# A change to a kernel

A Trainium2 kernel in raw Bass. Each change is traced through the code before it is run; then its result is given, and at the end why.

## The inputs

From the reference program:

~~~python
kernel_name = 'mk_seq_postln_d1_jaxref_r8_ae1b4d'
_drawn_inputs = setup_inputs
def setup_inputs(seed: int=0):
    np.random.seed(seed)
    _w = jnp.asarray
    def _L0_attn_setup():
        import jax, jax.numpy as jnp
        import numpy as np
        D_MODEL = 256
        H = 16
        D_K = D_MODEL // H
        key = jax.random.key(seed)
        ks = jax.random.split(key, 9)
        b, n, d = (2, 256, D_MODEL)
        s = 1.0 / np.sqrt(d)
        return {'x': jax.random.normal(ks[0], (b, n, d), jnp.float32), 'Wq': jax.random.normal(ks[1], (d, d), jnp.float32) * s, 'bq': jax.random.normal(ks[2], (d,), jnp.float32) * 0.01, 'Wk': jax.random.normal(ks[3], (d, d), jnp.float32) * s, 'bk': jax.random.normal(ks[4], (d,), jnp.float32) * 0.01, 'Wv': jax.random.normal(ks[5], (d, d), jnp.float32) * s, 'bv': jax.random.normal(ks[6], (d,), jnp.float32) * 0.01, 'Wo': jax.random.normal(ks[7], (d, d), jnp.float32) * s, 'bo': jax.random.normal(ks[8], (d,), jnp.float32) * 0.01}
    _L0_attn_in = _L0_attn_setup()
    def _L0_ffn_setup():
        import jax, jax.numpy as jnp
        import numpy as np
        B, S, H = (1, 128, 256)
        F = 128
        E = 16
        K = 2
        NS = 1
        ROUTE_SCALE = 1.0
        key = jax.random.key(seed)
        ks = jax.random.split(key, 8)
        def w(k, shape, fan_in):
            return jax.random.normal(k, shape, jnp.float32) * fan_in ** (-0.5)
        return {'hidden_states': jax.random.normal(ks[0], (B, S, H), jnp.float32), 'gate_w': w(ks[1], (H, E), H), 'expert_bias': jnp.zeros((E,), jnp.float32), 'shared_gate_w': w(ks[2], (H, F * NS), H), 'shared_up_w': w(ks[3], (H, F * NS), H), 'shared_down_w': w(ks[4], (F * NS, H), F * NS), 'experts_gate_up': w(ks[5], (E, H, 2 * F), H), 'experts_down': w(ks[6], (E, F, H), F)}
    _L0_ffn_in = _L0_ffn_setup()
    _d = {'L0_attn_x': _L0_attn_in['x'], 'L0_attn_Wq': _L0_attn_in['Wq'], 'L0_attn_bq': _L0_attn_in['bq'], 'L0_attn_Wk': _L0_attn_in['Wk'], 'L0_attn_bk': _L0_attn_in['bk'], 'L0_attn_Wv': _L0_attn_in['Wv'], 'L0_attn_bv': _L0_attn_in['bv'], 'L0_attn_Wo': _L0_attn_in['Wo'], 'L0_attn_bo': _L0_attn_in['bo'], 'L0_ffn_gate_w': _L0_ffn_in['gate_w'], 'L0_ffn_expert_bias': _L0_ffn_in['expert_bias'], 'L0_ffn_shared_gate_w': _L0_ffn_in['shared_gate_w'], 'L0_ffn_shared_up_w': _L0_ffn_in['shared_up_w'], 'L0_ffn_shared_down_w': _L0_ffn_in['shared_down_w'], 'L0_ffn_experts_gate_up': _L0_ffn_in['experts_gate_up'], 'L0_ffn_experts_down': _L0_ffn_in['experts_down']}
    _x0 = _d['L0_attn_x']
    _d['L0_attn_x'] = jax.random.normal(jax.random.fold_in(jax.random.key(seed), 1), (4, 1024, 256), dtype=_x0.dtype)
    del _x0
    return _d
def setup_inputs(seed=0):
    import zlib
    import numpy as np
    out = dict(_drawn_inputs(seed))
    spreads = {'L0_ffn_expert_bias': (0.0, 0.1)}
    factors = {'L0_attn_bq': 8.0, 'L0_attn_bk': 8.0}
    for name, (base, spread) in spreads.items():
        noise = np.random.default_rng([zlib.crc32(name.encode()), seed]).standard_normal(out[name].shape)
        drawn = base * np.exp(spread * noise) if base else spread * noise
        out[name] = jnp.asarray(drawn.astype(out[name].dtype))
    for name, factor in factors.items():
        out[name] = (out[name] * factor).astype(out[name].dtype)
    return out
~~~

## The kernel

This version passes the check below. Parts that the changes do not touch are left out, as marked.

~~~python
from contextlib import ExitStack
import numpy as np
import concourse.bass as bass
from concourse import mybir
F32 = mybir.dt.float32
BF16 = mybir.dt.bfloat16
I32 = mybir.dt.int32
U32 = mybir.dt.uint32
ALU = mybir.AluOpType
ACT = mybir.ActivationFunctionType
AX = mybir.AxisListType
CONSTANTS = 6
P = 128
B, N, D = 4, 1024, 256
H, DK = 16, 16
DC = D // P
# ... lines 17 to 22 left out
CT = CH // P
NT = N // P
TILES = B * NT
E, F, TOPK = 16, 128, 2
# ... lines 27 to 78 left out
def present(item, first, last):
    if last:
        return item in (("turn_max", 1, 0), ("turn_out", 1, 0), ("turn_out", 0, 0))
    return not (first and item == ("turn_out", 1, 0))
def ring_before(item, first, last, second=False):
    at = RING_USERS.index(item) - len(RING)
    while at >= 0:
        if present(RING_USERS[at], first, last):
# ... lines 87 to 99 left out
    slot = (c - (2 * B - EARLY_CHUNKS)) * 6 + g
    if slot < 0:
        return []
    per = len(EARLY) / (6 * EARLY_CHUNKS)
    return list(range(round(slot * per), round((slot + 1) * per)))
SECTIONS = 2
CHUNKS = B * HALVES
SEC_CHUNKS = CHUNKS // SECTIONS
SEC_TILES = TILES // SECTIONS
SEC_BLOCKS = SEC_TILES * TOPK + E
SEC_PAIRS = SEC_BLOCKS // 2
SEC_ROWS = SEC_BLOCKS * P
# ... lines 112 to 121 stand in the diff
    eng.wait_ge(sem, value)
def wait_apart(eng, sem, value, waited):
    eng.wait_ge(sem, value)
    eng.sem_inc(waited, 1)
def staggered(eng, stages, count, base=0, turns=None, until=None, beside=None):
    lag = max(b for b, _ in stages)
    def turn(t, k2, r):
        for behind, stage in stages:
            if isinstance(t, int) and not base <= t - behind < base + count:
                continue
            stage(t - behind, k2 + (r - behind) // 2, (r - behind) % 2)
    low, high = turns or (base, base + count + lag)
    start = max(base + lag + 2, low)
    start += start % 2
    end = min(base + count, high, until or high) // 2 * 2
    if start >= end:
        start = end = high
    for t in range(low, start):
        turn(t, t // 2, t % 2)
    if start < end:
        with eng.Fori(start // 2, end // 2) as j:
            turn(2 * j, j, 0)
            turn(2 * j + 1, j, 1)
    for t in range(end, high):
        turn(t, t // 2, t % 2)
        if beside is not None:
            beside(t)
def build(nc, x, xT, Wq, bq, Wk, bk, Wv, bv, Wo, bo, gate_w, expert_bias, sg_w, su_w, sd_w, gu_w, down_w, out):
    with ExitStack() as ctx:
# ... lines 151 to 156 left out
        qk_parts = dram("qk_parts", (2, 3, B * D, N), BF16)
        y_sorted = [dram(f"y_sorted{g}", (SEC_ROWS, ROW), F32) for g in range(SECTIONS)]
        z_back = dram("z_back", (TRASH + TRASHES * P, D), F32)
        ps = ctx.enter_context(nc.psum_tensor("ps", [P, 8, CH], F32))
        wqk = sb("wqk", [P, 2, DC, D], F32)
        wv = sb("wv", [P, DC, D], F32)
        wo = sb("wo", [P, DC, D], F32)
        bqk = sb("bqk", [P, 2, DC], F32)
        bv_all = sb("bv_all", [P, D], F32)
        bo_all = sb("bo_all", [P, D], F32)
# ... lines 167 to 170 left out
        wsd = sb("wsd", [P, D], F32)
        wgu = sb("wgu", [P, E, DC, 2 * F], F32)
        wdn = sb("wdn", [P, E, D], F32)
# ... lines 174 to 184 left out
        y_all = y_rows_all[:, :, 0:D]
        y_ids = y_rows_all[:, :, D:ROW].bitcast(I32)
        a_all = sb("a_all", [P, STEPS, NT, GW], F32)
        sh_all = a_all[:, :, :, :].rearrange("p a b c -> p (a b c)").rearrange("p (t d) -> p t d", d=D)
# ... lines 189 to 192 left out
        def piece(at, *dims):
            n = int(np.prod(dims))
            v = work[:, at:at + n]
            if len(dims) == 2:
                v = v.rearrange("p (a b) -> p a b", b=dims[1])
            if len(dims) == 3:
                v = v.rearrange("p (a b c) -> p a b c", b=dims[1], c=dims[2])
            return v
# ... lines 201 to 206 left out
        dve_waited = sem("dve_waited")
# ... lines 208 to 269 left out
        def max_parts(dve, i, qc):
# ... lines 271 to 281 left out
            dve.tensor_tensor(m_rest[:, tiles, :], m_neg[:, tiles, :], m_parts[:, tiles, 0, :],
                              ALU.subtract).then_inc(m_step, 1)
# ... lines 284 to 286 left out
            dve.tensor_tensor(m_parts[:, tiles, 2, :], m_rest[:, tiles, :], m_parts[:, tiles, 1, :],
                              ALU.subtract).then_inc(m_ready[qc], 1)
# ... lines 289 to 293 left out
        with ExitStack() as c1:
            xt = [piece(1024 * i, DC, CH) for i in range(2)]
            rest = [piece(2048 + 512 * t, CH) for t in range(4)]
            parts = [piece(4096 + 768 * t, 768).bitcast(BF16).rearrange("p (r t) -> p r t", r=3) for t in range(4)]
# ... lines 298 to 310 left out
            def _(sp):
# ... lines 312 to 314 left out
                def store(c, b, half):
                    for t in range(4):
                        sp.wait_ge(lo_ready, c * 4 + t + 1)
                        sp.dma_start(
                            qk_parts[t // 2, :, bass.ds(b * D + (t % 2) * P, P), half * CH:(half + 1) * CH]
                            .rearrange("r p t -> p r t"), parts[t]).then_inc(stored[t], 16)
                staggered(sp, [(0, load), (1, store)], CHUNKS, turns=(0, 4))
# ... lines 322 to 324 left out
                staggered(sp, [(0, load), (1, store)], CHUNKS, turns=(4, 8))
                load_stacks(sp, 1, 1)
                load_max(sp, 0, 0, 0)
                store(CHUNKS - 1, B - 1, 1)
# ... lines 329 to 331 left out
            def _(pool):
# ... lines 333 to 353 left out
                def low(c, b, half):
                    for t in range(4):
                        pool.wait_ge(mid_ready, c * 4 + t + 1)
                        pool.tensor_tensor(parts[t][:, 2, :], rest[t], parts[t][:, 1, :],
                                           ALU.subtract).then_inc(lo_ready, 1)
                staggered(pool, [(0, low)], CHUNKS)
# ... lines 360 to 363 left out
            def _(act):
                for i, (w, bias) in enumerate(((Wq, bq), (Wk, bk))):
                    act.dma_start(wqk[:, i], w.rearrange("(c p) n -> p c n", p=P)).then_inc(wqk_loaded[i], 16)
                    act.dma_start(bqk[:, i], bias).then_inc(bqk_loaded, 16)
                act.dma_start(wv[:, :, :], Wv.rearrange("(c p) n -> p c n", p=P)).then_inc(wv_loaded, 16)
                act.dma_start(bv_all[:, :], bv.partition_broadcast(P)).then_inc(bv_loaded, 16)
                act.dma_start(bo_all[:, :], bo.partition_broadcast(P)).then_inc(big_loaded, 16)
# ... lines 371 to 378 left out
                def high(c, t):
                    act.wait_ge(proj_ready[t], c + 1)
                    wait_count(act, stored[t], 16 * c)
                    act.activation(parts[t][:, 0, :], ps[:, t, :], ACT.Identity,
                                   bias=bqk[:, t // 2, t % 2:t % 2 + 1]).then_inc(hi_ready, 1)
# ... lines 384 to 392 left out
                staggered(act, [(0, split)], CHUNKS)
                act.wait_ge(big_loaded, 16 * 8)
            @blk.vector
            def _(dve):
# ... lines 397 to 409 left out
                def take(c, b, half):
                    for t in range(4):
# ... lines 412 to 414 left out
                        dve.scalar_tensor_tensor(rest[t], ps[:, t, :], bqk[:, t // 2, t % 2:t % 2 + 1],
                                                 parts[t][:, 0, :], ALU.add, ALU.subtract)\
                            .then_inc(rest_ready[t], 1)
                    for i in range(2):
                        dve.wait_ge(v_ready[i], c + 1)
                        for j in range(2):
                            tile = half * CT + 2 * i + j
                            ins = dve.tensor_tensor(
                                v_all[:, bass.ds(b * GROUPS, GROUPS), tile, :],
                                ps[:, 4 + i, j * D:(j + 1) * D].rearrange("p (g e) -> p g e", g=GROUPS),
                                bv_all[:, :].rearrange("p (g e) -> p g e", g=GROUPS), ALU.add)
                        ins.then_inc(v_copied[i], 1)
                        if isinstance(c, int):
                            early(c, 4 + i)
                staggered(dve, [(0, take)], CHUNKS, until=CHUNKS - 4)
            @blk.tensor
            def _(pe):
# ... lines 432 to 444 left out
                def project(c, b, half):
# ... lines 446 to 456 left out
                    for i in range(2):
# ... lines 458 to 460 left out
                        for j in range(2):
                            tt = 2 * i + j
                            for h in range(DC):
                                mm = pe.matmul(ps[:, 4 + i, j * D:(j + 1) * D],
# ... lines 465 to 469 left out
                staggered(pe, [(0, project)], CHUNKS, until=CHUNKS - 4)
        with ExitStack() as c2:
            probs = piece(0, PSLOTS * GH, CH)
            blank = wgu[:, :, :, :].rearrange("p e c n -> p (e c n)")[:, GH * N:GH * N + TRASHES * ROW] \
# ... lines 474 to 487 left out
            def _(sp):
# ... lines 489 to 497 left out
                for i in range(1, 14):
                    step(i, i % STACKS)
                    g, fill = divmod(i - 1, FILLS)
                    if g < SECTIONS:
                        sp.dma_start(y_sorted[g][fill * P * TRASHES:(fill + 1) * P * TRASHES, :]
# ... lines 503 to 507 left out
            def _(pool):
# ... lines 509 to 511 left out
                pool.iota(blank[:, :, D:ROW].bitcast(I32), [[P, TRASHES], [0, ROW - D]], base=TRASH,
# ... lines 513 to 537 left out
            def _(act):
                def exp(i, u):
# ... lines 540 to 542 left out
                    for pair in range(2):
                        act.wait_ge(score_ready, 2 * (NU * i + u) + pair + 1)
                        act.activation(probs[:, s + 2 * pair:s + 2 * pair + 2, off:CH],
                                       ps[:, SCORE_BANK + 2 * pair:SCORE_BANK + 2 * pair + 2, off:CH],
                                       ACT.Exp, scale=float(DK) ** -0.5).then_inc(exp_done, 1)
# ... lines 548 to 564 left out
            def _(dve):
                def normalise(i, qc):
# ... lines 567 to 571 left out
                    dve.tensor_tensor(a_all[:, bass.ds(i, 1), qc * CT:(qc + 1) * CT, :]
                                      .rearrange("p a t (h e) -> p (a t) h e", e=DK), o[:, :, :, 0:DK],
                                      recip[:, :, :].unsqueeze(3).broadcast_to((P, CT, GH, DK)), ALU.mult)\
                        .then_inc(a_written, 1)
                def step(i, first=False, last=False):
                    max_parts(dve, i, 1)
                    for item in ORDER:
                        what, n, _ = item
                        if item not in RING_USERS or not present(item, first, last):
# ... lines 581 to 592 left out
                step(STEPS - 1, last=True)
                normalise(STEPS - 1, 1)
            @blk.tensor
            def _(pe):
# ... lines 597 to 620 left out
                def ring_free(i, item, first, last, second=False):
                    before, ago = ring_before(item, first, last, second)
# ... lines 623 to 637 left out
                def step(i, k3, r, first=False, last=False, second=False):
                    pe.wait_ge(vg_ready, i + 1)
                    for item in ORDER:
                        what, n, pair = item
                        if item == ("max", 0, 0) and not last:
# ... lines 643 to 650 left out
                        elif present(item, first, last):
                            ring_free(i, item, first, last, second)
# ... lines 653 to 663 left out
                step(15, 5, 15 % STACKS, last=True)
# ... lines 665 to 669 left out
        chosen = sb("chosen", [P, TOPK, TILES], F32)
        weight = sb("weight", [P, TOPK, TILES], F32)
        row_of = sb("row_of", [P, TOPK, TILES], U32)
        block_expert = sb("block_expert", [P, SECTIONS * SEC_BLOCKS], U32)
        with ExitStack() as c3:
            def small(name, shape, dt=F32):
                return c3.enter_context(nc.sbuf_tensor(name, shape, dt))
            attn = [piece(1024 * r, CT, D) for r in range(2)]
            attnT = [piece(2048 + 1024 * r, DC, CH) for r in range(2)]
            xr = [piece(4096 + 1024 * r, CT, D) for r in range(2)]
            res = [piece(6144 + 1024 * r, CT, D) for r in range(2)]
            yT = [small(f"yT{r}", [P, DC, CH]) for r in range(2)]
            stats = small("stats", [P, CT, 6])
            moments = [small(f"moments{r}", [P, CT, 2]) for r in range(2)]
            rstd = [small(f"rstd{r}", [P, CT]) for r in range(2)]
            enl = small("enl", [P, CT, E])
            biased = small("biased", [P, CT, E])
            top = small("top", [P, CT, 8])
            top_at = small("top_at", [P, CT, 8], U32)
            gact = [wqk[:, r, :, :].rearrange("p c n -> p (c n)") for r in range(2)]
            TE = SEC_TILES * E
# ... lines 691 to 693 left out
            pick = [by_tile(picks_at[:, TE * j:TE * (j + 1)]) for j in range(TOPK)]
            at = 2 * TE
            sorting = small("sorting", [P, at + SEC_BLOCKS + (2 * TOPK + 1) * SEC_TILES])
            run = [by_tile(sorting[:, TE * j:TE * (j + 1)]) for j in range(2)]
            over = piece(4096, SEC_BLOCKS, E)
            before_blk = sorting[:, at:at + SEC_BLOCKS]
            at += SEC_BLOCKS
            row_f, top_s = [sorting[:, at + k * TOPK * SEC_TILES:at + (k + 1) * TOPK * SEC_TILES]
                            .rearrange("p (j t) -> p j t", j=TOPK) for k in range(2)]
            at += 2 * TOPK * SEC_TILES
            sum_s = sorting[:, at:at + SEC_TILES]
            cnt = [bv_all[:, E * j:E * (j + 1)] for j in range(8)]
            cnt_i = [bv_all[:, E * (8 + j):E * (9 + j)].bitcast(I32) for j in range(2)]
            pick_b = small("pick_b", [P, SEC_TILES, E], BF16)
            ys = [piece(2 * ROW * r, 2, ROW) for r in range(2)]
            ysT = [piece(1040 + 512 * r, DC, 2, P) for r in range(2)]
# ... lines 710 to 725 stand in the diff
            attn_ready = sem("attn_ready")
            aT_ready = sem("aT_ready")
            aT_copied = sem("aT_copied")
            wo_ready = sem("wo_ready")
            res_ready = sem("res_ready")
            stats_ready = sem("stats_ready")
            moments_ready = sem("moments_ready")
            rstd_step = sem("rstd_step")
            rstd_ready = sem("rstd_ready")
            y_ready = sem("y_ready")
            y_saved = sem("y_saved")
            yT_saved = sem("yT_saved")
# ... lines 738 to 748 left out
            scattered = [[[sem(f"scattered{g}_{j}_{q}") for q in range(2)] for j in range(TOPK)]
# ... lines 750 to 759 left out
            z_stored = [sem(f"z_stored{r}") for r in range(ZS)]
# ... lines 761 to 769 left out
            gathered = [sem(f"gathered{r}") for r in range(ZSLOTS)]
            first_added = sem("first_added")
            both_added = sem("both_added")
            stats2_ready = sem("stats2_ready")
            moments2_ready = sem("moments2_ready")
            rstd2_step = sem("rstd2_step")
            rstd2_ready = sem("rstd2_ready")
            normed = sem("normed")
            shift_step = sem("shift_step")
            out_ready = sem("out_ready")
            out_stored = [sem(f"out_stored{c}") for c in range(CHUNKS)]
            x_v = x.rearrange("b (t p) d -> p (b t) d", p=P)
            o_v = out.rearrange("b (t p) d -> p (b t) d", p=P)
# ... lines 783 to 792 stand in the diff
            blk = c3.enter_context(nc.Block())
            @blk.sync
            def _(sp):
# ... lines 796 to 805 stand in the diff
                def store(c):
                    sp.wait_ge(out_ready, c + 1)
                    sp.dma_start(o_v[:, c * CT:(c + 1) * CT, :], acc[c]).then_inc(out_stored[c], 16)
                def z_complete(g):
                    for r in range(ZS):
                        sp.wait_ge(z_stored[r], 32 * (g + 1) * SEC_PAIRS // ZS)
                def beside_rows(n):
                    if n == LAST_FROM:
# ... lines 814 to 821 stand in the diff
                        wait_count(sp, home_ready, n - 1)
                        sp.dma_start(ys[r], y_rows[g][:, bass.ds(2 * n - g * SEC_BLOCKS, 2), :])\
                            .then_inc(ys_loaded[r], 16)
                    for j in range(TOPK):
                        for q in range(2):
# ... lines 827 to 845 stand in the diff
                    pool.wait_ge(rstd_step, c + 1)
                    pool.tensor_tensor(rstd[r][:, :], rstd[r][:, :], minus_half[:, :], ALU.pow)\
                        .then_inc(rstd_ready, 1)
                def write_ids(j, low, high):
                    pool.iota(y_ids[:, low:high, :], [[P, high - low], [0, ROW - D]], base=(j * TILES + low) * P,
                              channel_multiplier=1).then_inc(ids_written, 1)
                def scatter(g, i):
                    j, t = divmod(i, SEC_TILES)
                    q, first = divmod(t, SEC_TILES // 2)
                    t += g * SEC_TILES
                    if j == 1 and first == 0:
                        pool.wait_ge(scattered[g][0][q], 16 * SEC_TILES // 2)
                        write_ids(1, t, t + SEC_TILES // 2)
                        pool.wait_ge(ids_written, 2 * g + q + 2)
                    pool.indirect_dma_start(
                        out=y_sorted[g], out_offset=bass.IndirectOffsetOnAxis(ap=row_of[:, j, t:t + 1], axis=0),
                        in_=y_rows_all[:, t, :], in_offset=None).then_inc(scattered[g][j][q], 16)
                def send_home(n):
                    pool.wait_ge(home_ready, n + 1)
                    pool.wait_ge(z_copied, n + 1)
                    for k in range(2):
                        pool.indirect_dma_start(
# ... lines 868 to 887 stand in the diff
                pool.wait_ge(ids_written, 1)
                SCATTERS = TOPK * SEC_TILES
                for g in range(SECTIONS):
                    pool.wait_ge(rows_ready, g + 1)
                    for i in range(SCATTERS if g == 0 else SENT_BEFORE):
# ... lines 893 to 901 stand in the diff
                    second_deviation(c, shifted=True)
            @blk.scalar
            def _(act):
                def gather_heads(c, b, r):
                    wait_count(act, aT_ready, c - 1)
                    act.activation(attn[r].rearrange("p t (g e) -> p t g e", g=GROUPS),
                                   a_all[:, bass.ds(b * GROUPS, GROUPS), r * CT:(r + 1) * CT, :]
                                   .rearrange("p g t e -> p t g e"), ACT.Copy).then_inc(attn_ready, 1)
                def copy_attn(c, b, r):
                    act.wait_ge(aT_ready, c + 1)
                    wait_count(act, wo_ready, 2 * c - 2)
                    act.activation(attnT[r], ps[:, 0:2, :], ACT.Copy).then_inc(aT_copied, 1)
# ... lines 914 to 922 left out
                def exp(c, b, r):
                    act.wait_ge(logit_ready, c + 1)
                    wait_count(act, route_step, RS * (c - 1) + 1)
                    act.activation(enl[:, :, :], ps[:, 6, 0:CT * E].rearrange("p (t e) -> p t e", e=E), ACT.Exp,
                                   scale=-1.0).then_inc(enl_ready, 1)
# ... lines 928 to 941 left out
                def result(n, k2, r):
                    act.wait_ge(z_ready, n + 1)
                    wait_count(act, z_stored[n % ZS], 32 * (n // ZS))
                    act.activation(zs[n % ZS], ps[:, 6 + r, :].rearrange("p (k d) -> p k d", k=2), ACT.Copy)\
                        .then_inc(z_copied, 1)
                def chunk_turns(low, high):
                    staggered(act, [(0, gather_heads), (0, copy_attn), (2, save_y), (2, copy_y), (3, exp)], CHUNKS,
                              turns=(low, high))
                chunk_turns(0, CHUNKS + 1)
                gate(0, 0, 0)
                save_y(CHUNKS - 1, B - 1, 1)
                copy_y(CHUNKS - 1, B - 1, 1)
                gate(1, 0, 1)
                exp(CHUNKS - 2, B - 1, 0)
                exp(CHUNKS - 1, B - 1, 1)
                staggered(act, [(0, gate)], CHUNKS, turns=(2, CHUNKS))
                act.wait_ge(wgu_loaded, 16)
                staggered(act, [(0, turned), (1, silu), (3, result)], PAIRS, until=2)
                for c in range(SEC_CHUNKS, CHUNKS):
# ... lines 961 to 967 stand in the diff
            @blk.vector
            def _(dve):
# ... lines 970 to 977 stand in the diff
                                                xr[r][:, 2 * i:2 * i + 2, :], ALU.add)
                    ins.then_inc(res_ready, 1)
                    dve.wait_ge(res_ready, c + 1)
                    for t in range(CT):
                        dve.bn_stats(stats[:, t, :], res[r][:, t, :]).then_inc(stats_ready, 1)
                    wait_apart(dve, stats_ready, CT * c + CT, dve_waited)
                    for t in range(CT):
                        dve.bn_aggr(moments[r][:, t, :], stats[:, t, :]).then_inc(moments_ready, 1)
                def norm(c, b, r):
                    dve.wait_ge(rstd_ready, c + 1)
                    for t in range(CT):
                        ins = dve.tensor_scalar(res[r][:, t, :], res[r][:, t, :],
                                                moments[r][:, t, 0:1], rstd[r][:, t:t + 1], ALU.subtract, ALU.mult)
                    ins.then_inc(y_ready, 1)
                def route(c, b, r):
                    tiles = bass.ds(c * CT, CT)
                    dve.wait_ge(enl_ready, c + 1)
                    dve.tensor_scalar(biased[:, :, :], enl[:, :, :], 1.0, None, ALU.add).then_inc(route_step, 1)
# ... lines 996 to 998 left out
                    dve.tensor_tensor(biased[:, :, :], scores_all[:, tiles, :],
                                      ebias[:, :].unsqueeze(1).broadcast_to((P, CT, E)), ALU.add)\
                        .then_inc(route_step, 1)
                    wait_apart(dve, route_step, RS * c + 3, dve_waited)
                    for t in range(CT):
                        dve.max(top[:, t, :], biased[:, t, :]).then_inc(route_step, 1)
                    wait_apart(dve, route_step, RS * c + 3 + CT, dve_waited)
# ... lines 1006 to 1008 left out
                    dve.tensor_copy(chosen[:, :, tiles].rearrange("p j t -> p t j"), top_at[:, :, 0:TOPK])\
                        .then_inc(route_step, 1)
                links = [0]
                def link(ins):
                    links[0] += 1
                    ins.then_inc(chain, 1)
                    dve.wait_ge(chain, links[0])
                def tiles_of(g):
                    return slice(g * SEC_TILES, (g + 1) * SEC_TILES)
                def pick_experts(g):
                    dve.wait_ge(route_step, RS * SEC_CHUNKS * (g + 1))
                    for j in range(TOPK):
                        link(dve.tensor_tensor(pick[j], iota_e[:, :].unsqueeze(1).broadcast_to((P, SEC_TILES, E)),
                                               chosen[:, j, tiles_of(g)].unsqueeze(2).broadcast_to((P, SEC_TILES, E)),
                                               ALU.is_equal))
                    dve.tensor_tensor(pick_b[:, :, :], pick[0], pick[1], ALU.add).then_inc(picked, 1)
                def weights(g):
                    prod = run[0]
                    for j in range(TOPK):
                        link(dve.tensor_tensor(prod, pick[j], scores_all[:, tiles_of(g), :], ALU.mult))
                        link(dve.tensor_reduce(top_s[:, j, :], prod, AX.X, ALU.add))
                    link(dve.tensor_tensor(sum_s, top_s[:, 0, :], top_s[:, 1, :], ALU.add))
                    link(dve.tensor_scalar(sum_s, sum_s, 1e-20, None, ALU.add))
                    link(dve.reciprocal(sum_s, sum_s))
                    link(dve.tensor_tensor(weight[:, :, tiles_of(g)], top_s,
                                           sum_s.unsqueeze(1).broadcast_to((P, TOPK, SEC_TILES)), ALU.mult))
                def expert_ends(g):
                    dve.wait_ge(counted, g + 1)
                    link(dve.tensor_copy(run[0], ps[:, COUNT_BANK, SEC_TILES * E:].rearrange("p (t e) -> p t e", e=E)))
                    at, s = 0, 1
                    while s < SEC_TILES:
                        dve.tensor_copy(run[1 - at][:, 0:s, :], run[at][:, 0:s, :]).then_inc(chain, 1)
                        links[0] += 1
                        link(dve.tensor_tensor(run[1 - at][:, s:SEC_TILES, :], run[at][:, s:SEC_TILES, :],
                                               run[at][:, 0:SEC_TILES - s, :], ALU.add))
                        at, s = 1 - at, 2 * s
                    assert at == 0
                    total = run[at][:, SEC_TILES - 1, :]
                    link(dve.tensor_scalar(cnt_i[0], total, float(P - 1), None, ALU.add))
# ... lines 1048 to 1051 left out
                    while s < E:
                        dve.tensor_copy(cnt[a + 1][:, 0:s], cnt[a][:, 0:s]).then_inc(chain, 1)
                        links[0] += 1
                        link(dve.tensor_tensor(cnt[a + 1][:, s:E], cnt[a][:, s:E], cnt[a][:, 0:E - s], ALU.add))
                        a, s = a + 1, 2 * s
                    link(dve.tensor_tensor(cnt[a + 1], cnt[a], cnt[0], ALU.subtract))
                    link(dve.tensor_scalar(cnt[a + 1], cnt[a + 1], float(P), None, ALU.mult))
                    return run[at], cnt[a], cnt[a + 1]
                def rows(g, up_to, first):
                    count = ps[:, COUNT_BANK, :].rearrange("p (j t e) -> p j t e", j=2, e=E)
                    base, prod = up_to, run[1]
                    link(dve.tensor_tensor(base, base, count[:, 1], ALU.subtract))
                    dve.tensor_tensor(base, base, count[:, 0], ALU.add).then_inc(counts_used, 1)
                    dve.wait_ge(counts_used, g + 1)
                    link(dve.tensor_tensor(base, base, first.unsqueeze(1).broadcast_to((P, SEC_TILES, E)), ALU.add))
                    for j in range(TOPK):
                        link(dve.tensor_tensor(prod, pick[j], base, ALU.mult))
                        link(dve.tensor_reduce(row_f[:, j, :], prod, AX.X, ALU.add))
                    dve.tensor_copy(row_of[:, :, tiles_of(g)], row_f).then_inc(rows_ready, 1)
                def block_experts(g, ends):
                    link(dve.tensor_tensor(over, iota_blk[:, :].unsqueeze(2).broadcast_to((P, SEC_BLOCKS, E)),
                                           ends.unsqueeze(1).broadcast_to((P, SEC_BLOCKS, E)), ALU.is_ge))
                    link(dve.tensor_reduce(before_blk, over, AX.X, ALU.add))
# ... lines 1075 to 1077 left out
                def shared_hidden(c):
                    dve.wait_ge(gact_ready, c + 1)
                    dve.wait_ge(up_ready, c + 1)
                    dve.tensor_tensor(gact[c % 2], gact[c % 2], ps[:, 4 * (c % 2) + 1, :], ALU.mult)\
                        .then_inc(hid_ready, 1)
                def shared_add(c):
                    for i in range(2):
# ... lines 1085 to 1087 left out
                        dve.tensor_tensor(sh_all[:, tiles, :], y_all[:, tiles, :],
                                          ps[:, 2 + i, :].rearrange("p (t d) -> p t d", d=D),
                                          ALU.add).then_inc(shared_done, 1)
                def take_home(n, k2, r):
                    dve.wait_ge(ys_loaded[r], 16 * k2 + 16)
                    dve.tensor_copy(home[:, bass.ds(2 * n, 2)], ys[r][:, :, D].bitcast(U32)).then_inc(home_ready, 1)
                def hidden(n, k2, r):
                    dve.wait_ge(gx_ready, n + 1)
                    wait_count(dve, hxT_ready, n - 1)
                    dve.tensor_tensor(hx[r], gx[r], ps[:, 2 + r, :].rearrange("p (k c) -> p k c", k=2)[:, :, F:2 * F],
                                      ALU.mult).then_inc(hx_ready, 1)
                def hidden_turned(n, k2, r):
                    dve.wait_ge(hxT_ready, n + 1)
                    wait_count(dve, z_ready, n - 1)
                    dve.tensor_copy(hxT[r], ps[:, 4 + r, 0:2 * P].rearrange("p (k t) -> p k t", k=2))\
                        .then_inc(hxT_copied, 1)
                def combine(u):
                    c, t = u // CT, u % CT
                    z, a = zg[u % ZSLOTS], acc[c]
                    dve.wait_ge(gathered[u % ZSLOTS], 16 * (u // ZSLOTS + 1))
                    dve.scalar_tensor_tensor(a[:, t, :], z[:, 0, :], weight[:, 0, u:u + 1], sh_all[:, u, :],
                                             ALU.mult, ALU.add).then_inc(first_added, 1)
                    dve.wait_ge(first_added, u + 1)
                    dve.scalar_tensor_tensor(a[:, t, :], z[:, 1, :], weight[:, 1, u:u + 1], a[:, t, :],
                                             ALU.mult, ALU.add).then_inc(both_added, 1)
# ... lines 1113 to 1128 stand in the diff
                    for u in last_tiles(t, SEC_TILES + NORM_BEHIND):
                        if u < SEC_TILES:
                            combine(u)
                        if u >= NORM_BEHIND:
                            second_norm(u - NORM_BEHIND)
                def chunk_turns(low, high):
                    staggered(dve, [(1, norm), (0, residual), (3, route)], CHUNKS, turns=(low, high))
                chunk_turns(0, CHUNKS)
                pick_experts(0)
                norm(CHUNKS - 1, B - 1, 1)
                up_to, ends, first_row = expert_ends(0)
                rows(0, up_to, first_row)
                shared_hidden(0)
# ... lines 1142 to 1153 left out
                shared_hidden(4)
                shared_add(3)
                up_to, ends, first_row = expert_ends(1)
                shared_hidden(5)
                shared_add(4)
                rows(1, up_to, first_row)
                shared_hidden(6)
                shared_add(5)
                weights(1)
                shared_hidden(7)
                shared_add(6)
                block_experts(1, ends)
# ... lines 1166 to 1171 stand in the diff
            def _(pe):
                def turn_attn(c, b, r):
                    pe.wait_ge(attn_ready, c + 1)
                    wait_count(pe, aT_copied, c)
                    for h in range(DC):
                        for t in range(CT):
                            mm = pe.transpose(ps[:, h, t * P:(t + 1) * P], attn[r][:, t, h * P:(h + 1) * P],
                                              ident[:, :])
                    mm.then_inc(aT_ready, 1)
                def project(c, b, r):
                    pe.wait_ge(aT_copied, c + 1)
                    wait_count(pe, res_ready, c)
                    for i in range(2):
                        for t in (2 * i, 2 * i + 1):
                            for h in range(DC):
                                mm = pe.matmul(ps[:, 2 + i, (t % 2) * D:(t % 2 + 1) * D],
# ... lines 1188 to 1206 left out
                def count_picks(g):
                    pe.wait_ge(picked, g + 1)
                    pb = pick_b[:, :, :].rearrange("p t e -> p (t e)")
                    pe.matmul(ps[:, COUNT_BANK, 0:SEC_TILES * E], before_b[:, :], pb, start=True, stop=True)
                    pe.matmul(ps[:, COUNT_BANK, SEC_TILES * E:], ones_b[:, :], pb, start=True, stop=True)\
# ... lines 1212 to 1221 left out
                def shared_down(c, b, r):
                    pe.wait_ge(hid_ready, c + 1)
                    for i in range(2):
                        wait_count(pe, shared_done, 2 * c + i - 1)
                        for t in (2 * i, 2 * i + 1):
                            mm = pe.matmul(ps[:, 2 + i, (t % 2) * D:(t % 2 + 1) * D],
# ... lines 1228 to 1230 left out
                def experts(n, what):
                    _, picks[what] = nc.values_load_multi_w_load_instructions(
                        block_expert[0:1, bass.ds(2 * n, 2)], engines=[mybir.EngineType.PE], min_val=0, max_val=E - 1,
                        skip_runtime_bounds_check_because="the experts are clamped to the last one")
# ... lines 1235 to 1257 left out
                def down(n, k2, r):
                    pe.wait_ge(hxT_copied, n + 1)
                    wait_count(pe, z_copied, n - 1)
                    for k in range(2):
                        e = picks["down"][k]
                        mm = pe.matmul(ps[:, 6 + r, D * k:D * (k + 1)], hxT[r][:, k, :],
                                       wdn[:, bass.ds(e, 1), :].squeeze(1), start=True, stop=True)
                    mm.then_inc(z_ready, 1)
                def chunk_turns(low, high):
                    staggered(pe, [(0, turn_attn), (3, logits), (2, turn_y), (0, project)], CHUNKS, turns=(low, high))
                def shared_turns(low, high):
                    staggered(pe, [(0, shared_gate_up), (1, shared_down)], CHUNKS, turns=(low, high))
# ... lines 1270 to 1293 left out
                staggered(pe, [(1, lambda n, k2, r: experts(n, "gate_up")), (3, lambda n, k2, r: experts(n, "down")),
                               (0, turn_rows), (1, gate_up), (2, turn_hidden), (3, down)], PAIRS)
_INS = ["x", "xT", "Wq", "bq", "Wk", "bk", "Wv", "bv", "Wo", "bo", "gate_w", "expert_bias", "sg_w", "su_w", "sd_w",
        "gu_w", "down_w"]
def kernel(**inputs):
# ... lines 1299 to 1305 left out
    given["xT"] = given["x"].reshape(B * N, D).T
# ... lines 1307 to 1316 left out
    args.append(nc.dram_tensor("out_0", (B, N, D), _mybir.dt.float32, kind="ExternalOutput").ap())
# ... lines 1318 to 1320 left out
~~~

## The check

Each version is built for the chip and then run in the instruction-level simulator with its race detector on. The run must end, and the outputs must be finite and agree with the reference within bounds. A version can fail by a data race, a semaphore race, a deadlock, NaN or inf, wrong values, a read of memory that it has not written, or a refusal by the build. The simulator fills memory that was never written with NaN and refuses most reads of bytes that still belong to an earlier tile.

## Change 1, to the kernel above

~~~diff
--- before.py
+++ after.py
@@ -112,10 +112,10 @@
 PAIRS = SECTIONS * SEC_PAIRS
 ROW = D + 4
 TRASH = TOPK * TILES * P
-TRASHES = 8
+TRASHES = 12
 FILLS = SEC_BLOCKS // TRASHES
-ZSLOTS = 5
-ZS = 4
+ZSLOTS = 8
+ZS = 6
 def wait_count(eng, sem, value):
     if isinstance(value, int) and value <= 0:
         return
@@ -710,16 +710,16 @@
             gx = [piece(2064 + 256 * r, 2, F) for r in range(2)]
             hx = [piece(2576 + 256 * r, 2, F) for r in range(2)]
             hxT = [piece(3088 + 256 * r, 2, P) for r in range(2)]
-            zs = [piece(3600 + 512 * r, 2, D) for r in range(ZS)]
             home = small("home", [P, 2 * PAIRS], U32)
-            zg = [piece(5648 + 512 * r, TOPK, D) for r in range(ZSLOTS)]
+            zg = [piece(3600 + 512 * r, TOPK, D) for r in range(ZSLOTS)]
             acc_all = stacks[:, :, :, :, :].rearrange("p a b c d -> p (a b c d)").bitcast(F32) \
                 .rearrange("p (t d) -> p t d", d=D)
             acc = [acc_all[:, c * CT:(c + 1) * CT, :] for c in range(CHUNKS)]
-            moments2 = [small(f"second_moments{r}", [P, CT, 2]) for r in range(2)]
+            zs = [acc_all[:, SEC_TILES + 2 * r:SEC_TILES + 2 * r + 2, :] for r in range(ZS)]
+            moments2 = [small(f"second_moments{r}", [P, CT, 2]) for r in range(CHUNKS)]
             stats2 = small("second_stats", [P, CT, 6])
-            rstd2 = [small(f"second_rstd{r}", [P, CT]) for r in range(2)]
-            shift2 = [small(f"second_shift{r}", [P, CT]) for r in range(2)]
+            rstd2 = [small(f"second_rstd{r}", [P, CT]) for r in range(CHUNKS)]
+            shift2 = [moments2[c][:, :, 0] for c in range(CHUNKS)]
             wgu_loaded = sem("wgu_loaded")
             x_loaded = [sem(f"x_loaded{r}") for r in range(2)]
             xb_ready = sem("xb_ready")
@@ -783,10 +783,10 @@
             RS = 4 + 2 * CT
             y_rows = [y_sorted[g].rearrange("(n p) d -> p n d", p=P) for g in range(SECTIONS)]
             z_tiles = z_back[0:TRASH, :].rearrange("(j t p) d -> p t j d", j=TOPK, p=P)
-            LAST_FROM = SEC_PAIRS + 7
+            LAST_FROM = SEC_PAIRS + 9
             SENT_BEFORE = 12
             COUNT_BANK = 7
-            NORM_BEHIND = CT + 3
+            NORM_BEHIND = 2 * CT + 2
             def last_tiles(t, tiles=SEC_TILES):
                 low, high = [4 * (s - LAST_FROM) // 3 for s in (t, t + 1)]
                 return [u for u in range(low, high) if 0 <= u < tiles]
@@ -796,10 +796,9 @@
                 def load_x(c, b, r):
                     wait_count(sp, res_ready, c - 1)
                     sp.dma_start(xr[r], x_v[:, bass.ds(c * CT, CT), :]).then_inc(x_loaded[r], 16)
-                staggered(sp, [(0, load_x)], CHUNKS, turns=(0, 2))
+                staggered(sp, [(0, load_x)], CHUNKS)
                 sp.dma_start(wgu[:, :, :, :].rearrange("p e c n -> p (e c) n"),
                              gu_w.rearrange("e (c p) n -> p (e c) n", p=P)).then_inc(wgu_loaded, 16)
-                staggered(sp, [(0, load_x)], CHUNKS, turns=(2, CHUNKS))
                 def load_z(u):
                     wait_count(sp, both_added, u - ZSLOTS + 1)
                     sp.dma_start(zg[u % ZSLOTS], z_tiles[:, u]).then_inc(gathered[u % ZSLOTS], 16)
@@ -814,8 +813,6 @@
                         z_complete(0)
                     for u in last_tiles(n):
                         load_z(u)
-                    if n == PAIRS - 1:
-                        store(0)
                 for g in range(SECTIONS):
                     def load_rows(n, k2, r):
                         wait_count(sp, ysT_ready, n - 1)
@@ -827,19 +824,21 @@
                             sp.wait_ge(scattered[g][j][q], 16 * SEC_TILES // 2)
                     staggered(sp, [(0, load_rows)], SEC_PAIRS, base=g * SEC_PAIRS,
                               until=LAST_FROM if g else None, beside=beside_rows if g else None)
-                for c in range(1, SEC_CHUNKS):
-                    store(c)
+                store(0)
+                store(1)
                 z_complete(1)
                 for u in range(SEC_TILES, TILES):
                     load_z(u)
+                    if u in (SEC_TILES + ZSLOTS, SEC_TILES + ZSLOTS + 2):
+                        store(2 + (u - SEC_TILES - ZSLOTS) // 2)
                 for c in range(CHUNKS):
                     sp.wait_ge(out_stored[c], 16)
             @blk.gpsimd
             def _(pool):
                 def add_bias(c, b, r):
                     pool.wait_ge(x_loaded[r], 16 * b + 16)
-                    pool.tensor_tensor(xr[r], xr[r], bo_all[:, :].unsqueeze(1).broadcast_to((P, CT, D)),
-                                       ALU.add).then_inc(xb_ready, 1)
+                    for t in range(CT):
+                        pool.tensor_tensor(xr[r][:, t, :], xr[r][:, t, :], bo_all[:, :], ALU.add).then_inc(xb_ready, 1)
                 def deviation(c, b, r):
                     wait_apart(pool, moments_ready, CT * c + CT, pool_waited)
                     pool.tensor_scalar(rstd[r][:, :], moments[r][:, :, 1], EPS, None, ALU.add).then_inc(rstd_step, 1)
@@ -868,20 +867,18 @@
                             out=z_back, out_offset=bass.IndirectOffsetOnAxis(ap=home[:, 2 * n + k:2 * n + k + 1], axis=0),
                             in_=zs[n % ZS][:, k, :], in_offset=None).then_inc(z_stored[n % ZS], 16)
                 def second_deviation(c, shifted=False):
-                    r = c % 2
+                    r = c
                     pool.wait_ge(moments2_ready, CT * c + CT)
-                    if c >= SEC_CHUNKS + 2:
-                        pool.wait_ge(normed, CT * (c - 1 - SEC_CHUNKS))
                     pool.tensor_scalar(rstd2[r][:, :], moments2[r][:, :, 1], EPS, None, ALU.add)\
                         .then_inc(rstd2_step, 1)
                     pool.wait_ge(rstd2_step, c + 1)
                     last = pool.tensor_tensor(rstd2[r][:, :], rstd2[r][:, :], minus_half[:, :], ALU.pow)
                     if shifted:
                         last.then_inc(shift_step, 1)
-                        pool.tensor_scalar(shift2[r][:, :], moments2[r][:, :, 0], -1.0, None, ALU.mult)\
+                        pool.tensor_scalar(shift2[r], moments2[r][:, :, 0], -1.0, None, ALU.mult)\
                             .then_inc(shift_step, 1)
                         pool.wait_ge(shift_step, 2 * (c + 1 - SEC_CHUNKS))
-                        last = pool.tensor_tensor(shift2[r][:, :], shift2[r][:, :], rstd2[r][:, :], ALU.mult)
+                        last = pool.tensor_tensor(shift2[r], shift2[r], rstd2[r][:, :], ALU.mult)
                     last.then_inc(rstd2_ready, 1)
                 write_ids(0, 0, TILES)
                 staggered(pool, [(0, add_bias), (1, deviation)], CHUNKS)
@@ -893,9 +890,9 @@
                         scatter(g, i)
                 for n in range(PAIRS):
                     send_home(n)
-                    if n < SCATTERS - SENT_BEFORE:
-                        scatter(1, SENT_BEFORE + n)
-                    c, left = divmod(n - (LAST_FROM + 2), 3)
+                    for i in range(SENT_BEFORE + 2 * n, min(SENT_BEFORE + 2 * n + 2, SCATTERS)):
+                        scatter(1, i)
+                    c, left = divmod(n - (LAST_FROM + 1), 3)
                     if 0 <= c < SEC_CHUNKS and left == 0:
                         second_deviation(c)
                 for c in range(SEC_CHUNKS, CHUNKS):
@@ -961,7 +958,7 @@
                     act.wait_ge(rstd2_ready, c + 1)
                     for t in range(CT):
                         act.activation(acc[c][:, t, :], acc[c][:, t, :], ACT.Identity,
-                                       scale=rstd2[c % 2][:, t:t + 1], bias=shift2[c % 2][:, t:t + 1])\
+                                       scale=rstd2[c][:, t:t + 1], bias=shift2[c][:, t:t + 1])\
                             .then_inc(normed, 1)
                     act.wait_ge(normed, CT * (c + 1 - SEC_CHUNKS))
                     act.dma_start(o_v[:, c * CT:(c + 1) * CT, :], acc[c]).then_inc(out_stored[c], 16)
@@ -970,8 +967,8 @@
                 def residual(c, b, r):
                     wait_count(dve, yT_ready, c - 1)
                     wait_count(dve, y_saved, c - 1)
-                    dve.wait_ge(xb_ready, c + 1)
                     for i in range(2):
+                        wait_apart(dve, xb_ready, CT * c + 2 * i + 2, dve_waited)
                         dve.wait_ge(wo_ready, 2 * c + i + 1)
                         ins = dve.tensor_tensor(res[r][:, 2 * i:2 * i + 2, :],
                                                 ps[:, 2 + i, :].rearrange("p (t d) -> p t d", d=D),
@@ -1113,16 +1110,14 @@
                     dve.wait_ge(both_added, u + 1)
                     dve.bn_stats(stats2[:, t, :], a[:, t, :]).then_inc(stats2_ready, 1)
                     dve.wait_ge(stats2_ready, u + 1)
-                    if t == 0:
-                        wait_count(dve, rstd2_ready, c - 1)
-                    dve.bn_aggr(moments2[c % 2][:, t, :], stats2[:, t, :]).then_inc(moments2_ready, 1)
+                    dve.bn_aggr(moments2[c][:, t, :], stats2[:, t, :]).then_inc(moments2_ready, 1)
                 def second_norm(u):
                     c, t = u // CT, u % CT
                     if t == 0:
                         dve.wait_ge(rstd2_ready, c + 1)
                     a = acc[c][:, t, :]
-                    ins = dve.tensor_scalar(a, a, moments2[c % 2][:, t, 0:1],
-                                            rstd2[c % 2][:, t:t + 1], ALU.subtract, ALU.mult)
+                    ins = dve.tensor_scalar(a, a, moments2[c][:, t, 0:1],
+                                            rstd2[c][:, t:t + 1], ALU.subtract, ALU.mult)
                     if t == CT - 1:
                         ins.then_inc(out_ready, 1)
                 def last_stage(t):
@@ -1166,6 +1161,8 @@
                 shared_add(7)
                 staggered(dve, [(0, take_home), (1, hidden), (2, hidden_turned)], PAIRS, until=LAST_FROM // 2 * 2,
                           beside=last_stage)
+                for t in range(PAIRS + 2, LAST_FROM + 3 * (SEC_TILES + NORM_BEHIND) // 4 + 1):
+                    last_stage(t)
                 for u in range(SEC_TILES, TILES):
                     combine(u)
             @blk.tensor
~~~

### Trace

1. The diff in order.
 - TRASHES 8→12, ZSLOTS 5→8, ZS 4→6: `blank`, `z_back`, FILLS, `z_stored`, `gathered`.
 - `zs` moves from `work` into `acc_all`; `zg` moves to 3600. `moments2` and `rstd2` get one buffer per chunk; `shift2` becomes a view of `moments2`.
 - LAST_FROM goes to SEC_PAIRS+9, NORM_BEHIND to 2*CT+2.
 - SP: `wgu` load after every `load_x`; `store(0..3)` relocated.
 - Pool: `add_bias` per tile; `normed` wait dropped; scatters two per pair; deviations at LAST_FROM+1.
 - ACT: scale and bias indices. DVE: `xb_ready` waits, `rstd2_ready` wait dropped, tail loop of `last_stage`.

2. Constants. CHUNKS=8, CT=4, SEC_TILES=16, SEC_BLOCKS=48, SEC_PAIRS=24, PAIRS=48, ROW=260, TRASH=8192. FILLS is 48/12=4. In `for i in range(1, 14)`, `divmod(i - 1, 4)` gives g=0 for i=1..4 and g=1 for i=5..8; the rest fail `g < SECTIONS`. Each fill covers 1536 rows, four make 6144=SEC_ROWS, so no row is left unfilled. With GH=4 (STEPS=16, GW=64), `blank` ends at 4096+12*260=7216, inside the 8192 floats of `wgu`. The largest trash id is 8192+1535, below the `z_back` rows 9728. The bodies of the fill wait are left out.

3. Can two home DMAs in flight hit the same trash row? Trash ids repeat every 12 blocks if the omitted layout is block by block, which is six pairs. `result(n)` waits `z_stored[n % 6]` at 32*(n//6), so pair n+6 is copied only after pair n is stored, and `send_home(n+6)` waits `z_copied`. Twelve blocks at most are out, matching TRASHES=12.

4. `z_complete(g)` waits 32*(g+1)*24//6 = 128 or 256. Each slot gets four pairs per section, two DMAs of 16 each: 128. The count is full, and later pairs of a slot cannot fill it early because of the same `result` wait. ACT's pairs use `until=2`, so start=6 exceeds end=2 and n is always a Python integer for `n % ZS`.

5. New place of `zs`: tiles 16+2r..17+2r, r=0..5, so tiles 16..27 of `acc_all`, i.e. chunks 4..6. Does `combine` of section 1 overwrite a slot still being sent? `combine(16)` waits `gathered[0]` at 48; `load_z(16)` is issued after `z_complete(1)`, which waits for every z store. Section 0 uses tiles 0..15. The first write, `result(0)`, follows `hidden(0)`, which is behind all of DVE's routing work. Closed.

6. New place of `zg`: 3600..7696 floats, against the old end of 8208. `hxT` ends at 3600. It overlaps `attnT[1]` (3072..4096), `over` (4096..4864), `xr` and `res`. The first `load_z` comes after `z_complete(0)`, which follows pool sends, ACT results and DVE `hidden`, and those follow `block_experts(1, ends)` and the chunk phase. Slot reuse: `load_z(u)` waits `both_added` at u-7, so tile u-8 is consumed; `gathered` is waited at 16*(u//8+1). Consistent.

7. Tile schedule. LAST_FROM=33. `last_tiles(33)`=[0], (34)=[1], (35)=[2,3], and so on to (44)=[14,15]. SP: start 26, end 32, unrolled 32..47 with `beside`, so all 16 tiles load. At 32 the range is -2..0, empty. DVE: `until`=32, high=50, `beside` covers 32..49. NORM_BEHIND=10 needs 26 positions. The tail is range(50, 33+78//4+1)=50,51,52: positions 22,23, then 24, then 25. `second_norm(15)` is reached, and `out_ready` reaches 4.

8. Is there a cycle between Pool and DVE? Pool does deviations 0..3 at n=34, 37, 40, 43, after `send_home(n)`. They need combine(3), (7), (11), (15), at DVE turns 35, 38, 41, 44. DVE waits on `rstd2_ready` first at position 10 (turn 41), then 14 (44), 18 (47), 22 (50).
 - Deviation 0 needs result(34), whose `hidden_turned(34)` is DVE turn 36, before 41.
 - Deviation 1 needs `hidden_turned(37)`, turn 39, before 44.
 - Deviation 2: turn 42, before 47; combine(11) in turn 41 needs only deviation 0.
 - Deviation 3: turn 45, before 50.
 If Pool stalled after `send_home(40)`, the `z_stored` counts alone would let ACT go on to `result(46)`, six ahead. No cycle.

9. SP tail. `store(0)` and `store(1)` need DVE turns 43 and 46, which depend on loads already issued. `load_z(16..23)` need at most 16 `both_added`, all from section 0. `load_z(24)` needs combine(16), after DVE's last `second_norm`; its data was loaded. `u in (24, 26)` gives `store(2)` and `store(3)`. ACT stores 4..7. Every `out_stored` gets its 16.

10. Removed waits. The `normed` and `rstd2_ready` waits guarded two-deep buffers; each chunk now owns `moments2[c]` and `rstd2[c]`, so nothing is reused. `stats2` is touched only by DVE, and the dropped wait never covered it.

11. In-place shift. `shift2[c]` is `moments2[c][:, :, 0]`. Pool waits `moments2_ready` at 4c+4, takes column 1, negates column 0 in place, waits `shift_step` 2*(c-3), multiplies in place, then increments `rstd2_ready`. DVE's `second_norm` reads the mean only for chunks 0..3, which are not shifted; ACT reads the shifted column for 4..7 after `rstd2_ready`. The [P,1] slice of a stride-2 view is a per-partition operand, legal for ACT.

12. `add_bias` gives four increments per chunk. `residual` waits 4c+2 and 4c+4, covering tiles 0,1 and 2,3. The Trainium skill's GPSIMD page says an instruction completes when all eight cores finish and each core works in order, so the count implies the earlier tiles. `load_x` still waits `res_ready`. No other printed line waits `xb_ready`.

13. `wgu` now loads after `load_x(7)`, which needs `res_ready` 6; that chain does not use `wgu`. ACT waits `wgu_loaded` before the pairs. Symbolic turns of `load_x` are the same 2..7.

14. Scatters: 12 before, then 12+2n and 13+2n for n=0..9, reaching 31; beyond that the range is empty. At i=16 and 24 the ids waits are 4 and 5, matching increments 1+2+2.

15. Space: six more `moments2` (192 bytes), six more `rstd2` (96), two fewer `shift2` (32): net 256 bytes before padding. The total cannot be formed from the printed lines. Five more semaphores are small against the 256 on the core, of which some are reserved.

16. No fault follows from the printed lines. The riskiest new access is `zs` inside chunks 4..6 of `acc_all`; `z_complete(1)` before `load_z(16)` closes it. What remains is the unseen fill code and the SBUF total. The forecast is a pass.

Verdict before the run: it passes the check (chance of passing: 85 in 100).

### Result

The version passed the check. It also gave the right result on a Trainium2 chip.

## Why change 1 passed

A near version failed with a data race:

~~~text
RaceCondition: Single-core race (core 0)
WRITE(second_rstd0) without proper synchronization with prior op READ(second_rstd0) which is DVE instruction #1420, but this WRITE is only synchronized with DVE instructions through #1415.
Prior Instruction I-9260 : DVE TensorScalarPtr out=[dt.float32@stacks_set+512:[[8192, 128], [1, 256]]] in=[dt.float32@stacks_set+512:[[8192, 128], [1, 256]], dt.float32@second_moments0_set+4:[[8, 128], [1, 1]], dt.float32@second_rstd0_set+2:[[4, 128], [1, 1]]] op0=AluOpType.subtract reverse0=False op1=AluOpType.mult reverse1=False apply_transpose=False is_tensor_scalar_addr=False is_scalar_tensor_tensor=False is_tensor_tensor_scan=False negate_second_output=False 
[cut]
~~~

From that version to this one (the hunks that bear on the fault; 2 others are left out):

~~~diff
--- before.py
+++ after.py
@@ -717,8 +717,8 @@
             acc = [acc_all[:, c * CT:(c + 1) * CT, :] for c in range(CHUNKS)]
             zs = [acc_all[:, SEC_TILES + 2 * r:SEC_TILES + 2 * r + 2, :] for r in range(ZS)]
-            moments2 = [small(f"second_moments{r}", [P, CT, 2]) for r in range(2)]
+            moments2 = [small(f"second_moments{r}", [P, CT, 2]) for r in range(CHUNKS)]
             stats2 = small("second_stats", [P, CT, 6])
-            rstd2 = [small(f"second_rstd{r}", [P, CT]) for r in range(2)]
-            shift2 = [small(f"second_shift{r}", [P, CT]) for r in range(2)]
+            rstd2 = [small(f"second_rstd{r}", [P, CT]) for r in range(CHUNKS)]
+            shift2 = [moments2[c][:, :, 0] for c in range(CHUNKS)]
             wgu_loaded = sem("wgu_loaded")
             x_loaded = [sem(f"x_loaded{r}") for r in range(2)]
@@ -868,8 +868,6 @@
                             in_=zs[n % ZS][:, k, :], in_offset=None).then_inc(z_stored[n % ZS], 16)
                 def second_deviation(c, shifted=False):
-                    r = c % 2
+                    r = c
                     pool.wait_ge(moments2_ready, CT * c + CT)
-                    if c >= SEC_CHUNKS + 2:
-                        pool.wait_ge(normed, CT * (c - 1 - SEC_CHUNKS))
                     pool.tensor_scalar(rstd2[r][:, :], moments2[r][:, :, 1], EPS, None, ALU.add)\
                         .then_inc(rstd2_step, 1)
@@ -1113,7 +1111,5 @@
                     dve.bn_stats(stats2[:, t, :], a[:, t, :]).then_inc(stats2_ready, 1)
                     dve.wait_ge(stats2_ready, u + 1)
-                    if t == 0:
-                        wait_count(dve, rstd2_ready, c - 1)
-                    dve.bn_aggr(moments2[c % 2][:, t, :], stats2[:, t, :]).then_inc(moments2_ready, 1)
+                    dve.bn_aggr(moments2[c][:, t, :], stats2[:, t, :]).then_inc(moments2_ready, 1)
                 def second_norm(u):
                     c, t = u // CT, u % CT
@@ -1121,6 +1117,6 @@
                         dve.wait_ge(rstd2_ready, c + 1)
                     a = acc[c][:, t, :]
-                    ins = dve.tensor_scalar(a, a, moments2[c % 2][:, t, 0:1],
-                                            rstd2[c % 2][:, t:t + 1], ALU.subtract, ALU.mult)
+                    ins = dve.tensor_scalar(a, a, moments2[c][:, t, 0:1],
+                                            rstd2[c][:, t:t + 1], ALU.subtract, ALU.mult)
                     if t == CT - 1:
                         ins.then_inc(out_ready, 1)
~~~

The easiest break was the lengthened lag between `combine` and `second_norm`. `NORM_BEHIND` went from 7 to 10, while `last_stage` runs `combine(u)` and then `second_norm(u - NORM_BEHIND)`. Pool's `second_deviation(2)` waits only for `moments2_ready` at 12, which `combine(11)` supplies. With lag 10, only `second_norm(0)` precedes that point. `send_home(40)`, just before it on Pool, also puts it behind `hidden_turned(40)` in DVE turn 42, and so behind `second_norm(1)`; nothing orders it after `second_norm(2)` and `second_norm(3)`, which still have to read chunk 0's deviation.

The near version kept two buffers indexed `c % 2`, so chunk 2 wrote `second_rstd0`. The message names the read: DVE #1420 takes `second_rstd0_set+2`, which is tile 2, while the write is ordered only through #1415. The writing instruction is cut from the message, but only `second_deviation` writes `rstd2`, and for chunk 4 it waits for `moments2_ready` at 20, after every `second_norm`; so the write is in `second_deviation(2)`.

The rule, from the code and the message: a write to a reused buffer must be ordered after its last reader. Here `rstd2` has one buffer for each of `CHUNKS`, and `r = c` selects it, so no later chunk writes it. In the starting kernel, lag 7 put `second_norm(3)` at position 10, before `combine(11)`.

The same edit removes a second hazard, which the message does not report: with two buffers and lag 10, `combine(8)` would overwrite tile 0's mean in `moments2[0]` before `second_norm(0)` at position 10.

The trace in hindsight. Step 10 decided it: "each chunk now owns `moments2[c]` and `rstd2[c]`, so nothing is reused". It did not connect this to the new lag of step 7, and step 16 named `zs` as the riskiest access, while the near run points to `rstd2`.

The recount agrees: tiles 0 to 15 load over turns 33 to 44, deviations come at 34, 37, 40 and 43, the tail covers 50 to 52, and the added buffers net 256 bytes.

Steps 2 and 3 leaned on the omitted fill wait and row layout, and step 15 on an unprinted space total. The pass settles that the build had room and that these lines work in this version.

To carry over. When a change lengthens the lag between a producer stage and a consumer stage on one engine, recount whether rotating buffers still outlive their last reader, including writes from another engine that wait only on the producer's semaphore.
